# A change to a kernel

A Trainium2 kernel in raw Bass. Each change is traced through the code before it is run; then its result is given, and at the end why.

## The inputs

The reference program's inputs, by name, type and shape:

~~~text
x: float32 [16, 64, 256]
ctx_1024: float32 [16, 256, 256]
L0_xattn_Wq: float32 [256, 256]
L0_xattn_Wk: float32 [256, 256]
L0_xattn_Wv: float32 [256, 256]
L0_xattn_Wo: float32 [256, 256]
L0_xattn_pre_g: float32 [256]
L0_xattn_pre_b: float32 [256]
L0_xattn_ln_g: float32 [256]
L0_xattn_ln_b: float32 [256]
L0_attn_W_qkv: float32 [256, 768]
L0_attn_b_qkv: float32 [768]
L0_attn_W_out: float32 [256, 256]
L0_attn_b_out: float32 [256]
L0_ffn_Wg: float32 [256, 8]
L0_ffn_W1: float32 [8, 256, 1024]
L0_ffn_b1: float32 [8, 1024]
L0_ffn_W2: float32 [8, 1024, 256]
L0_ffn_b2: float32 [8, 256]
~~~

## The kernel

This version passes the check below. Parts that the changes do not touch are left out, as marked.

~~~python
import numpy as np
import concourse.bass as bass
from concourse import mybir
from contextlib import ExitStack
FP32 = mybir.dt.float32
ALU = mybir.AluOpType
ACT = mybir.ActivationFunctionType
AX = mybir.AxisListType
P = 128
B, SQ, D = 16, 64, 256
SK = 256
PAIRS = B // 2
DK = D // P
XH, XD = 8, 32
EPS = 1e-5
CLIP = 10000.0
XSCALE = 1.0 / 16.0
E, FF, CAP = 8, 1024, 256
NT = PAIRS
AH, AD = 16, 16
ASCALE = 0.25
MASKED = -1e30
BF16 = mybir.dt.bfloat16
I32 = mybir.dt.int32
U32 = mybir.dt.uint32
FC = FF // P
SHIFTS = [26, 22, 18, 14, 10, 6, 2, 0]
ROUTE = {name: k + 1 for k, name in enumerate(
    ("lead", "gt_bf", "eq_bf", "eqok", "sel_bf", "slot"))}
SW_ALL = 16 * 6
ACONST = 22
FCONST = 1
def build(nc, t, h_dram, out):
    ctx = ExitStack()
    with ctx:
        def sb(name, shape, dt=FP32):
            return ctx.enter_context(nc.sbuf_tensor(name, shape, dt))
        def sem(name):
            return ctx.enter_context(nc.semaphore(name))
        def at_least(engine, s, value, start=0):
            if not isinstance(value, int) or value > 0:
                engine.wait_ge(s, value + start)
        def alone(engine):
            engine.sem_inc(passed, 1)
        bank = [ctx.enter_context(nc.psum_tensor(f"bank{i}", [P, 512], FP32)) for i in range(8)]
        wq, wk, wv, wo = (sb(n, [P, DK, D]) for n in ("wq", "wk", "wv", "wo"))
        preg, preb = sb("preg", [P, DK]), sb("preb", [P, DK])
        lng, lnb = sb("lng", [P, D]), sb("lnb", [P, D])
        ident = sb("ident", [P, P])
        minus_half = sb("minus_half", [P, 8])
        x = sb("x", [P, PAIRS, D])
        x_base = sb("x_base", [P, PAIRS, D])
        wo_out = sb("wo_out", [P, PAIRS, D])
        x_stats, x_mv = sb("x_stats", [P, PAIRS, 6]), sb("x_mv", [P, PAIRS, 2])
        x_r2 = sb("x_r2", [P, PAIRS])
        x_negmean, x_r, x_v, x_rr = (sb(n, [P, PAIRS]) for n in ("x_negmean", "x_r", "x_v", "x_rr"))
        shared = sb("shared", [P, 8, 1024])
        ctxT = [shared[:, u, :].rearrange("p (c n) -> p c n", c=DK) for u in range(2)]
        ctxN = [shared[:, 2 + u, :].rearrange("p (k n) -> p k n", k=4) for u in range(2)]
# ... lines 60 to 63 left out
        c_veps = sb("c_veps", [P, 4])
        c_rstd = sb("c_rstd", [P, 4])
        zT = shared[:, 6, :].rearrange("p (c n) -> p c n", c=DK)
        zq = sb("zq", [P, D])
        zqT = sb("zqT", [P, DK, P])
        kT = shared[:, 7, :].rearrange("p (c n) -> p c n", c=2)
        bdq = sb("bdq", [P, 2, 4, P])
        v1 = [sb(f"v1_{u}", [P, 4, XH, XD + 1]) for u in range(2)]
        mx, tmx, nmx = sb("mx", [P, XH]), sb("tmx", [P, XH]), sb("nmx", [P, XH])
        nlo, elo = sb("nlo", [P, XH]), sb("elo", [P, XH])
        prob = sb("prob", [P, XH, SK])
        probT = sb("probT", [P, XH, 2, P])
        rsum = sb("rsum", [P, XH, 1])
        o_n = sb("o_n", [P, D])
        o_stats, o_mv = sb("o_stats", [P, 6]), sb("o_mv", [P, 2])
        o_negmean, o_veps, o_rstd = sb("o_negmean", [P, 1]), sb("o_veps", [P, 1]), sb("o_rstd", [P, 1])
        zo, ong, on = sb("zo", [P, D]), sb("ong", [P, D]), sb("on", [P, D])
        onT = sb("onT", [P, DK, P])
        sw = sb("sw", [P, 3, DK, D])
        swo = sb("swo", [P, DK, D])
        bqk = sb("bqk", [P, 2, 2])
        bv, bo = sb("bv", [P, D]), sb("bo", [P, D])
        head_rows = sb("head_rows", [P, 8, SQ])
        causal = sb("causal", [P, 8, SQ], BF16)
        rep_id = sb("rep_id", [P, P], BF16)
        x2, x2b = sb("x2", [P, NT, D]), sb("x2b", [P, NT, D])
        a_stats, a_mv = sb("a_stats", [P, 6]), sb("a_mv", [P, 2])
        a_negmean, a_veps, a_rstd = sb("a_negmean", [P, 1]), sb("a_veps", [P, 1]), sb("a_rstd", [P, 1])
        z1, z1T = sb("z1", [P, D]), sb("z1T", [P, DK, P])
        sqT = sb("sqT", [P, 2, P])
        bdk = sb("bdk", [P, 2, 2, 8, SQ])
        vbd = [sb(f"vbd{u}", [P, 2, 8, 2, AD + 1]) for u in range(2)]
        amx = sb("amx", [P, AH, 1])
        aprob = sb("aprob", [P, AH, SQ])
        aprobT = sb("aprobT", [P, 8, P])
        asum = sb("asum", [P, AH, 1])
        ao, aoT = sb("ao", [P, D]), sb("aoT", [P, DK, P])
        x3 = [sb(f"x3_{u}", [P, D]) for u in range(2)]
        f_stats, f_mv = sb("f_stats", [P, 6]), sb("f_mv", [P, 2])
        f_negmean, f_veps, f_rstd = sb("f_negmean", [P, 1]), sb("f_veps", [P, 1]), sb("f_rstd", [P, 1])
        hh = [sb(f"hh{u}", [P, D]) for u in range(2)]
# ... lines 105 to 129 left out
        token = [sb(f"token{u}", [P, 2]) for u in range(2)]
        g_part = sb("g_part", [P, 2])
        g_slot = [sb(f"g_slot{u}", [P, 2]) for u in range(2)]
        tok = [[sb(f"tok{u}_{q}", [P, 1], U32) for q in range(2)] for u in range(2)]
        tok_out = [[sb(f"tok_out{u}_{q}", [P, 1], U32) for q in range(2)] for u in range(2)]
        ex = [[sb(f"ex{u}_{q}", [P, D]) for q in range(2)] for u in range(2)]
        exT = sb("exT", [P, DK, CAP])
        w1 = [shared[:, 4 * u:4 * u + 2, :].rearrange("p c n -> p (c n)").rearrange("p (c n) -> p c n", c=DK) for u in range(2)]
        w2 = [shared[:, 4 * u + 2:4 * u + 4, :].rearrange("p c n -> p (c n)").rearrange("p (c n) -> p c n", c=FC) for u in range(2)]
        b1 = sb("b1", [P, E, FC])
        b2 = [sb(f"b2_{u}", [P, D]) for u in range(2)]
        hid = sb("hid", [P, FC, CAP])
        yb = sb("yb", [P, 2, D])
        y = [[sb(f"y{u}_{q}", [P, D]) for q in range(2)] for u in range(2)]
        S = [bank[0], bank[1]]
        R = [bank[2], bank[3]]
        PT = [bank[4], bank[5]]
        O = bank[6][:, 0:XH * (XD + 1)].rearrange("p (h e) -> p h e", h=XH)
# ... lines 148 to 171 left out
        aoT_mm, aoT_set, ap_mm, x3_step, fr_set, h_set, hT_mm, hT_set, lg_mm, lg_set = (sem(n) for n in (
            "aoT_mm", "aoT_set", "ap_mm", "x3_step", "fr_set", "h_set", "hT_mm", "hT_set", "lg_mm", "lg_set"))
        x3_out = [sem(f"x3_out{u}") for u in range(2)]
        h_out = [sem(f"h_out{u}") for u in range(2)]
        fconst_set, shift_step = sem("fconst_set"), sem("shift_step")
        b1_in = sem("b1_in")
        w_ffn_in = [sem(f"w_ffn_in{u}") for u in range(2)]
        gate_set, row_mm, wg_set, base_step = sem("gate_set"), sem("row_mm"), sem("wg_set"), sem("base_step")
        search_step, votes_mm = sem("search_step"), sem("votes_mm")
        route_step, lim_mm, tie_mm, slot_mm, info_set = sem("route_step"), sem("lim_mm"), sem("tie_mm"), sem("slot_mm"), sem("info_set")
        hot_set, found_mm, found_step, exT_mm, exT_set = (sem(n) for n in (
            "hot_set", "found_mm", "found_step", "exT_mm", "exT_set"))
        ex_in = [[sem(f"ex_in{u}_{q}") for q in range(2)] for u in range(2)]
        y_out = [sem(f"y_out{q}") for q in range(2)]
        gate_col_set, info_step, zero_set = sem("gate_col_set"), sem("info_step"), sem("zero_set")
        up_mm, hid_set, down_mm, y_step = (sem(n) for n in ("up_mm", "hid_set", "down_mm", "y_step"))
        AO = bank[6][:, 0:AH * (AD + 1)].rearrange("p (h e) -> p h e", h=AH)
        LG = bank[6][:, 3 * P:4 * P]
        X = bank[7]
        passed, half_set = sem("passed"), sem("half_set")
        block = ctx.enter_context(nc.Block())
        def schedule(step, loop, after={}):
            for n in range(2):
                step(n, n % 2, n + 1, True, n > 0, True, False)
                after.get(n, lambda: None)()
            with loop(1, 3) as i:
                step(2 * i, 0, i + 1, True, True, True, True)
                step(2 * i + 1, 1, i + 2, True, True, True, True)
            after.get(NT - 3, lambda: None)()
            for n in range(NT - 2, NT):
                step(n, n % 2, (n + 1) // 2 + 1, n < NT - 1, True, False, True)
                after.get(n, lambda: None)()
        @block.sync
        def _(sp):
# ... lines 206 to 221 left out
            sp.dma_start(x[:, 0:1, :], x_pairs[:, 0:1, :]).then_inc(x0_in, 16)
            sp.dma_start(wv[:, :, :], t["wv"].rearrange("(c p) n -> p c n", p=P)).then_inc(wv_in, 16)
            load_pair(0, 0)
            sp.dma_start(x[:, 1:PAIRS, :], x_pairs[:, 1:PAIRS, :]).then_inc(x_in, 16)
            for w, n in ((wk, "wk"), (wq, "wq"), (wo, "wo")):
                sp.dma_start(w[:, :, :], t[n].rearrange("(c p) n -> p c n", p=P)).then_inc(w_in, 16)
            for w, n in ((preg, "preg"), (preb, "preb")):
                sp.dma_start(w[:, :], t[n]).then_inc(w_in, 16)
            for w, n in ((lng, "lng"), (lnb, "lnb")):
                sp.dma_start(w[:, :], t[n].rearrange("(a n) -> a n", a=1).to_broadcast([P, D])).then_inc(w_in, 16)
            load_pair(1, 1)
            with sp.Fori(0, 3) as i:
# ... lines 234 to 237 left out
            sp.dma_start(wg[:, :, :], t["wg"].rearrange("(c p) n -> p c n", p=P)).then_inc(sw_in, 16)
            sp.dma_start(bqk[:, :, :], t["bqk"]).then_inc(sw_in, 16)
            for w, n in ((bv, "bv"), (bo, "bo")):
                sp.dma_start(w[:, :], t[n].rearrange("(a n) -> a n", a=1).to_broadcast([P, D])).then_inc(sw_in, 16)
            sp.dma_start(b1[:, :, :], t["b1"]).then_inc(b1_in, 16)
            def load_expert(e, u):
                at_least(sp, y_step, 4 * (e - 1))
                alone(sp)
                sp.dma_start(w1[u][:, :, :], t["w1"][bass.ds(e, 1), :, :].rearrange("a (c p) n -> p (a c) n", p=P)).then_inc(w_ffn_in[u], 16)
                sp.dma_start(w2[u][:, :, :], t["w2"][bass.ds(e, 1), :, :].rearrange("a (c p) n -> p (a c) n", p=P)).then_inc(w_ffn_in[u], 16)
                sp.dma_start(b2[u][:, :], t["b2"][bass.ds(e, 1), :].to_broadcast([P, D])).then_inc(w_ffn_in[u], 16)
            sp.wait_ge(pv_mm, NT)
            load_expert(0, 0)
            load_expert(1, 1)
            with sp.Fori(0, NT // 2) as i:
                for u in range(2):
                    n = 2 * i + u
                    sp.wait_ge(x3_step, 4 * n + 1)
                    alone(sp)
                    sp.dma_start(out[bass.ds(n * P, P), :], x3[u][:, :]).then_inc(x3_out[u], 16)
                    sp.wait_ge(h_set, n + 1)
                    alone(sp)
                    sp.dma_start(h_dram[bass.ds(n * P, P), :], hh[u][:, :]).then_inc(h_out[u], 16)
            with sp.Fori(1, 4) as i:
                load_expert(2 * i, 0)
# ... lines 263 to 265 left out
        W_ALL = 16 * 7
        @block.tensor
        def _(pe):
            pe.sem_inc(onT_mm, 1)
            mm, tr = nc.tensor.matmul, nc.tensor.transpose
            def keys_values(m, u, half):
                for k in range(2):
                    kt = 2 * half + k
                    for c in range(DK):
                        last = mm(R[half][:, k * D:(k + 1) * D], ctxT[u][:, c, kt * P:(kt + 1) * P], wv[:, c, :],
                                  start=(c == 0), stop=(c == DK - 1))
                last.then_inc(v_mm, 1)
            def z_transpose(m, u):
                pe.wait_ge(z_set, m + 1)
                for c in range(DK):
                    for k in range(4):
                        last = tr(R[c][:, k * P:(k + 1) * P], zN[u][:, k, c * P:(c + 1) * P], ident[:, :])
                    last.then_inc(zT_mm, 1)
            def zq_transpose(m):
                pe.wait_ge(zq_set, m + 1)
                for c in range(DK):
                    last = tr(X[:, c * P:(c + 1) * P], zq[:, c * P:(c + 1) * P], ident[:, :])
                last.then_inc(zqT_mm, 1)
            def key_project(m, g):
                pe.wait_ge(zTa_set, m + 1)
                pe.wait_ge(zTv_set, m + 1)
                pe.wait_ge(v_set, 2 * m + g + 1)
                for c in range(DK):
                    last = mm(R[g][:, :], wk[:, c, g * P:(g + 1) * P], zT[:, c, :], start=(c == 0), stop=(c == DK - 1))
                last.then_inc(k_mm, 1)
# ... lines 296 to 303 left out
            def out_transpose(n):
                pe.wait_ge(on_set, n + 1)
                for c in range(DK):
                    last = tr(X[:, D + c * P:D + (c + 1) * P], on[:, c * P:(c + 1) * P], ident[:, :])
                last.then_inc(onT_mm, 1)
            def out_project(n, to):
                pe.wait_ge(onT_set, n + 1)
                for c in range(DK):
                    last = mm(to[:, 0:D], onT[:, c, :], wo[:, c, :], start=(c == 0), stop=(c == DK - 1))
                last.then_inc(wo_mm, 1)
# ... lines 314 to 402 left out
            def xattn_last():
                pe.wait_ge(wo_set, NT)
                out_transpose(NT - 1)
                out_project(NT - 1, X)
# ... lines 407 to 416 left out
            def z1_transpose(m):
                pe.wait_ge(z1_set, m + 1)
                at_least(pe, av_set, m)
                for c in range(DK):
                    last = tr(R[0][:, c * P:(c + 1) * P], z1[:, c * P:(c + 1) * P], ident[:, :])
                last.then_inc(z1T_mm, 1)
# ... lines 423 to 430 left out
            def v_project(m):
                for b in range(2):
                    for c in range(DK):
                        for r in range(2):
                            last = mm(R[0][64 * r:64 * r + 64, b * D:(b + 1) * D], z1T[:, c, 64 * b:64 * b + 64],
                                      sw[:, 2, c, :], start=(c == 0), stop=(c == DK - 1))
                last.then_inc(av_mm, 1)
# ... lines 438 to 446 left out
            def ao_project(n):
                pe.wait_ge(aoT_set, n + 1)
                for c in range(DK):
                    last = mm(X[:, 0:D], aoT[:, c, :], swo[:, c, :], start=(c == 0), stop=(c == DK - 1))
                last.then_inc(ap_mm, 1)
            def h_transpose(n, u):
                pe.wait_ge(h_set, n + 1)
                pe.wait_ge(bdk_set, min(n + 3, NT) if isinstance(n, int) else n + 3)
                for c in range(DK):
                    last = tr(R[1][:, c * P:(c + 1) * P], hh[u][:, c * P:(c + 1) * P], ident[:, :])
                last.then_inc(hT_mm, 1)
            def gate_logits(n, norms):
                pe.wait_ge(hT_set, n + 1 + 1)
                at_least(pe, ao_step, 2 * norms)
                at_least(pe, lg_set, n, 1)
                for c in range(DK):
                    last = mm(LG, wg_rep[:, c, :, :], hT[:, c, :], start=(c == 0), stop=(c == DK - 1))
                last.then_inc(lg_mm, 1)
# ... lines 465 to 472 left out
            def prob_transpose_attn(n, g):
                pe.wait_ge(aexp_set, 2 * n + g + 1)
                at_least(pe, apT_set, 2 * n)
                for k in range(4):
                    last = tr(PT[g][:, k * P:(k + 1) * P], aprob[:, 8 * g + 2 * k:8 * g + 2 * k + 2, :], ident[:, :])
                last.then_inc(apT_mm, 1)
# ... lines 479 to 501 left out
            def attn_last():
                ao_transpose(NT - 1)
                h_transpose(NT - 2, 0)
                ao_project(NT - 1)
                gate_logits(NT - 2, NT)
                h_transpose(NT - 1, 1)
                gate_logits(NT - 1, NT)
# ... lines 509 to 521 left out
            pe.wait_ge(route_step, ROUTE["lead"])
            mm(X[:, 0:E], ones_f[:, :], lead[:, :], start=True, stop=True).then_inc(lim_mm, 1)
            def marked(to, marks, start, stop):
                mm(to, upto_bf[:, :], marks[:, :, :], start=start, stop=False)
                for k in range(NT - 1):
                    last = mm(to[:, (k + 1) * E:NT * E], ones_bf[:, :],
                              marks[:, k:k + 1, :].to_broadcast([P, NT - 1 - k, E]), start=False,
                              stop=(stop and k == NT - 2))
                return last
# ... lines 531 to 534 left out
            pe.wait_ge(route_step, ROUTE["eq_bf"])
            marked(R[0][:, 0:NT * E], eq_bf, False, True).then_inc(tie_mm, 1)
            pe.wait_ge(route_step, ROUTE["sel_bf"])
            marked(R[1][:, 0:NT * E], sel_bf, True, True).then_inc(slot_mm, 1)
            def slots(e):
                pe.wait_ge(hot_set, e + 1)
                at_least(pe, found_step, 4 * e - 3)
                for q in range(2):
                    for k in range(NT):
                        last = mm(X[:, 8 * q:8 * q + 5], hot[:, k, q * P:(q + 1) * P],
                                  info[:, bass.ds(e, 1), k, :], start=(k == 0), stop=(k == NT - 1))
                last.then_inc(found_mm, 1)
            def ex_transpose(e, u, turn):
                for q in range(2):
                    pe.wait_ge(ex_in[u][q], 16 * turn)
                    for c in range(DK):
                        last = tr(bank[6][:, c * CAP + q * P:c * CAP + (q + 1) * P], ex[u][q][:, c * P:(c + 1) * P],
                                  ident[:, :])
                last.then_inc(exT_mm, 1)
            def up(e, u, fs):
                for f in fs:
                    if f % 2 == 0:
                        at_least(pe, hid_set, 8 * e - 6 + f)
                    for c in range(DK):
                        last = mm(bank[f // 2][:, (f % 2) * CAP:(f % 2 + 1) * CAP], w1[u][:, c, f * P:(f + 1) * P],
                                  exT[:, c, :], start=(c == 0), stop=(c == DK - 1))
                    if f % 2 == 1:
                        last.then_inc(up_mm, 1)
            def down(e, u, q):
                at_least(pe, y_step, 4 * e - 3 + 2 * q)
                for f in range(FC):
                    if q == 0:
                        pe.wait_ge(hid_set, FC * e + f + 1)
                    last = mm(bank[4 + q][:, 0:D], hid[:, f, q * P:(q + 1) * P], w2[u][:, f, :],
                              start=(f == 0), stop=(f == FC - 1))
                last.then_inc(down_mm, 1)
            def ffn_step(e, u, load, more, post, ahead, second):
                turn = load - u
                pe.wait_ge(exT_set, e + 1)
                pe.wait_ge(w_ffn_in[u], 48 * turn)
                up(e, u, range(0, 2))
                if more:
                    slots(e + 1)
                up(e, u, range(2, 8))
                down(e, u, 0)
                if more:
                    ex_transpose(e + 1, 1 - u, turn + u)
                down(e, u, 1)
# ... lines 583 to 587 left out
        def _(dve):
            dve.sem_inc(lg_set, 1)
            v = nc.vector
            def link(ins, s, value, apart=False):
                ins.then_inc(s, 1)
                dve.wait_ge(s, value)
                if apart:
                    alone(dve)
            def ctx_stats(m, u, load):
                dve.wait_ge(ctxN_in[u], 16 * load)
                at_least(dve, z_set, m)
                for k in range(4):
# ... lines 600 to 606 left out
            def query(m):
                at_least(dve, zqT_mm, m)
                v.tensor_scalar(zq[:, :], x[:, bass.ds(m, 1), :], x_negmean[:, bass.ds(m, 1)], x_rr[:, bass.ds(m, 1)],
                                ALU.add, ALU.mult).then_inc(zq_set, 1)
            def evac_z(m):
                dve.wait_ge(zT_mm, 2 * m + 2)
                v.tensor_scalar(zT[:, 1, :], R[1][:, :], preg[:, 1:2], preb[:, 1:2], ALU.mult, ALU.add).then_inc(zTv_set, 1)
            def evac_q(m):
                dve.wait_ge(q_mm, m + 1)
                for j in range(4):
                    last = v.tensor_copy(bdq[32 * j:32 * j + 32, :, j, :],
                                         X[32 * j:32 * j + 32, 0:D].rearrange("p (g n) -> p g n", g=2))
                last.then_inc(q_set, 1)
            def row_max(n, p):
                dve.wait_ge(s_mm, 4 * n + p + 1)
                h = slice(2 * p, 2 * p + 2)
                link(v.tensor_scalar(prob[:, h, :], S[p % 2][:, :].rearrange("p (j k) -> p j k", j=2),
                                     CLIP / XSCALE, -CLIP / XSCALE, ALU.min, ALU.max), max_step, 12 * n + 3 * p + 1)
                link(v.reduce_max(mx[:, h], prob[:, h, :], AX.X), max_step, 12 * n + 3 * p + 2)
                v.tensor_scalar(nmx[:, h], mx[:, h], -XSCALE, None, ALU.mult).then_inc(max_step, 1)
            def evac_probT(n, p):
                dve.wait_ge(pT_mm, 4 * n + p + 1)
                v.tensor_copy(probT[:, 2 * p:2 * p + 2, :, :],
                              PT[0][:, :].rearrange("p (j k n) -> p j k n", j=2, k=2)).then_inc(pT_setv, 1)
            def evac_onT(n):
                dve.wait_ge(onT_mm, n + 1 + 1)
                v.tensor_copy(onT[:, :, :], X[:, D:2 * D].rearrange("p (c n) -> p c n", c=DK)).then_inc(onT_set, 1)
            def z_out(n):
                dve.wait_ge(ro_set, n + 1)
                v.tensor_scalar(zo[:, :], o_n[:, :], o_negmean[:, :], o_rstd[:, :], ALU.add, ALU.mult).then_inc(zo_set, 1)
# ... lines 637 to 706 left out
            def z_attn(m):
                dve.wait_ge(ar_set, m + 1)
                v.tensor_scalar(z1[:, :], x2[:, bass.ds(m, 1), :], a_negmean[:, :], a_rstd[:, :],
                                ALU.add, ALU.mult).then_inc(z1_set, 1)
            def attn_max(n, g):
                dve.wait_ge(as_mm, 2 * n + g + 1)
                hs = slice(8 * g, 8 * g + 8)
                grid = S[g][:, :].rearrange("p (h k) -> p h k", h=8)
                link(v.reduce_max(amx[:, hs, :], grid, AX.X), amax_step, 4 * n + 2 * g + 1)
                v.tensor_tensor(aprob[:, hs, :], grid, amx[:, hs, :].to_broadcast([P, 8, SQ]),
                                ALU.subtract).then_inc(amax_step, 1)
# ... lines 718 to 736 left out
            def attn_norm(n):
                dve.wait_ge(apv_mm, n + 1)
                link(v.reciprocal(asum[:, :, :], AO[:, :, AD:AD + 1]), ao_step, 2 * n + 1)
                v.tensor_tensor(ao[:, :].rearrange("p (h e) -> p h e", h=AH), AO[:, :, 0:AD],
                                asum[:, :, :].to_broadcast([P, AH, AD]), ALU.mult).then_inc(ao_step, 1)
# ... lines 742 to 752 left out
            def z_ffn(n, u, sent):
                dve.wait_ge(fr_set, n + 1)
                at_least(dve, h_out[u], 16 * sent, 16)
                v.tensor_scalar(hh[u][:, :], x3[u][:, :], f_negmean[:, :], f_rstd[:, :], ALU.add, ALU.mult).then_inc(h_set, 1)
            def keep_logits(n):
                dve.wait_ge(lg_mm, n + 1)
                v.tensor_copy(gate_row[:, bass.ds(n * P, P)], LG).then_inc(lg_set, 1)
# ... lines 760 to 785 left out
            def attn_last():
                z_ffn(NT - 2, 0, 3)
                attn_residual(NT - 1, 1, 3)
                keep_logits(NT - 2)
                z_ffn(NT - 1, 1, 3)
# ... lines 791 to 822 left out
            def route(ins, name):
                link(ins, route_step, ROUTE[name])
# ... lines 825 to 837 left out
            def one_hot(e):
                for k in range(NT):
                    last = v.tensor_scalar(hot[:, k, :], slot_ids[:, :], slot[:, k, bass.ds(e, 1)], None, ALU.is_equal)
                last.then_inc(hot_set, 1)
            def find(e, u):
                dve.wait_ge(found_mm, e + 1)
                link(v.tensor_copy(found[:, :, :], X[:, 0:16].rearrange("p (q c) -> p q c", q=2)[:, :, 0:5]),
                     found_step, 4 * e + 1)
                for q in range(2):
                    last = v.tensor_tensor(tok[u][q][:, :], found[:, q, 0:1], found[:, q, 1:2], ALU.add)
                last.then_inc(found_step, 1)
                v.tensor_tensor(token[u][:, :], found[:, :, 0], found[:, :, 1], ALU.add)
                link(v.tensor_tensor(g_part[:, :], found[:, :, 2], found[:, :, 3], ALU.add), found_step, 4 * e + 3)
                v.tensor_tensor(g_slot[u][:, :], g_part[:, :], found[:, :, 4], ALU.add).then_inc(found_step, 1)
            def evac_exT(e):
                dve.wait_ge(exT_mm, e + 1)
                v.tensor_copy(exT[:, :, :], bank[6][:, :].rearrange("p (c n) -> p c n", c=DK)).then_inc(exT_set, 1)
            def expert_out(e, u, q):
                at_least(dve, y_out[q], 16 * (e - 1))
                if not isinstance(e, int) or e > 1:
                    alone(dve)
                v.tensor_copy(tok_out[u][q][:, :], token[u][:, q:q + 1])
                dve.wait_ge(down_mm, 2 * e + q + 1)
                link(v.tensor_tensor(yb[:, q, :], bank[4 + q][:, 0:D], b2[u][:, :], ALU.add), y_step, 4 * e + 2 * q + 1)
                v.tensor_scalar(y[u][q][:, :], yb[:, q, :], g_slot[u][:, q:q + 1], None, ALU.mult).then_inc(y_step, 1)
            def ffn_step(e, u, load, more, post, ahead, second):
                if more:
                    find(e + 1, 1 - u)
                if ahead:
                    one_hot(e + 2)
                dve.wait_ge(w_ffn_in[u], 48 * (load - u))
                expert_out(e, u, 0)
                if more:
                    evac_exT(e + 1)
                expert_out(e, u, 1)
            one_hot(0)
            dve.wait_ge(info_set, 1)
            find(0, 0)
            one_hot(1)
            evac_exT(0)
            schedule(ffn_step, dve.Fori)
        @block.scalar
        def _(act):
# ... lines 881 to 883 left out
            def exps(n, p):
                act.wait_ge(max_step, 12 * n + 3 * p + 3)
                for j in range(2):
                    h = 2 * p + j
                    last = a.activation(prob[:, h, :], prob[:, h, :], ACT.Exp,
                                        bias=nmx[:, h:h + 1], scale=XSCALE)
                last.then_inc(exp_set, 1)
            def evac_v(m, u, half):
                act.wait_ge(v_mm, 2 * m + half + 1)
                at_least(act, pv_mm, m - 1)
                a.copy(v1[u][:, 2 * half:2 * half + 2, :, 0:XD],
                       R[half][:, :].rearrange("p (k h e) -> p k h e", k=2, h=XH)).then_inc(v_set, 1)
            def evac_k(m, g):
                act.wait_ge(k_mm, 2 * m + g + 1)
                a.copy(kT[:, g, :], R[g][:, :]).then_inc(k_set, 1)
            def evac_z(m):
                act.wait_ge(zT_mm, 2 * m + 1)
                a.activation(zT[:, 0, :], R[0][:, :], ACT.Identity, bias=preb[:, 0:1], scale=preg[:, 0:1]).then_inc(zTa_set, 1)
                act.wait_ge(zqT_mm, m + 1)
                for c in range(DK):
                    last = a.activation(zqT[:, c, :], X[:, c * P:(c + 1) * P], ACT.Identity, bias=preb[:, c:c + 1],
                                        scale=preg[:, c:c + 1])
                last.then_inc(zqT_set, 1)
            def evac_probT(n, p):
                act.wait_ge(pT_mm, 4 * n + p + 1)
                a.copy(probT[:, 2 * p:2 * p + 2, :, :],
                       PT[1][:, :].rearrange("p (j k n) -> p j k n", j=2, k=2)).then_inc(pT_seta, 1)
            def evac_wo(n, bank_):
                act.wait_ge(wo_mm, n + 1)
                a.copy(wo_out[:, bass.ds(n, 1), :], bank_[:, 0:D].rearrange("p (a n) -> p a n", a=1)).then_inc(wo_set, 1)
            def xattn_first():
                evac_v(0, 0, 0)
                evac_v(0, 0, 1)
                act.wait_ge(w_in, W_ALL)
                evac_z(0)
                evac_k(0, 0)
                evac_k(0, 1)
# ... lines 921 to 944 left out
            def gelus(first, last_):
                act.wait_ge(wo_set, last_ + 1)
                for n in range(first, last_):
                    a.activation(wo_out[:, n, :], wo_out[:, n, :], ACT.Gelu).then_inc(gelu_set, 1)
            def evac_z1T(m):
                act.wait_ge(z1T_mm, m + 1)
                a.copy(z1T[:, :, :], R[0][:, 0:D].rearrange("p (c n) -> p c n", c=DK)).then_inc(z1T_set, 1)
            def evac_sq(m):
                act.wait_ge(qk_mm, m + 1)
                for g in range(2):
                    last = a.activation(sqT[:, g, :], R[1][:, g * P:(g + 1) * P], ACT.Identity, bias=bqk[:, 0, g:g + 1])
                last.then_inc(sqT_set, 1)
            def attn_exp(n, g):
                act.wait_ge(amax_step, 4 * n + 2 * g + 2)
                hs = slice(8 * g, 8 * g + 8)
                a.activation(aprob[:, hs, :], aprob[:, hs, :], ACT.Exp, scale=ASCALE).then_inc(aexp_set, 1)
            def evac_aoT(n):
                act.wait_ge(aoT_mm, n + 1)
                a.copy(aoT[:, :, :], X[:, 0:D].rearrange("p (c n) -> p c n", c=DK)).then_inc(aoT_set, 1)
            def evac_hT(n):
                act.wait_ge(hT_mm, n + 1)
                a.copy(hT[:, :, :], R[1][:, 0:D].rearrange("p (c n) -> p c n", c=DK)).then_inc(hT_set, 1)
            def evac_aprobT(n, g):
                act.wait_ge(apT_mm, 2 * n + g + 1)
                a.copy(aprobT[:, 4 * g:4 * g + 4, :], PT[g][:, :].rearrange("p (k n) -> p k n", k=4)).then_inc(apT_set, 1)
            def attn_step(n, u, load, proj, post, ahead, second):
                if second:
                    evac_hT(n - 2)
# ... lines 973 to 982 left out
            def attn_last():
                act.wait_ge(lg_set, NT - 2 + 1)
                a.activation(gate_row[:, 0:(NT - 2) * P], gate_row[:, 0:(NT - 2) * P], ACT.Sigmoid)
                act.sem_inc(passed, 1)
                evac_aoT(NT - 1)
                evac_hT(NT - 2)
                evac_hT(NT - 1)
# ... lines 990 to 994 left out
            upper = gate_row[:, :].bitcast(BF16).rearrange("p (n h) -> p n h", h=2)[:, :, 1]
            act.wait_ge(lg_set, NT - 1 + 1)
            a.activation(gate_row[:, (NT - 2) * P:(NT - 1) * P], gate_row[:, (NT - 2) * P:(NT - 1) * P],
                         ACT.Sigmoid).then_inc(gate_set, 1)
            act.wait_ge(gate_set, 1)
            a.copy(gate_hi[:, 0:(NT - 1) * P], upper[:, 0:(NT - 1) * P])
            act.wait_ge(lg_mm, NT)
            a.activation(gate_row[:, (NT - 1) * P:NT * P], LG, ACT.Sigmoid).then_inc(gate_set, 1)
            act.wait_ge(gate_set, 2)
            a.copy(gate_hi[:, (NT - 1) * P:NT * P], upper[:, (NT - 1) * P:NT * P]).then_inc(gate_set, 1)
            act.wait_ge(b1_in, 16)
            with act.Fori(0, E) as e:
                for f in range(FC):
                    if f % 2 == 0:
                        act.wait_ge(up_mm, 4 * e + f // 2 + 1)
                    a.activation(hid[:, f, :], bank[f // 2][:, (f % 2) * CAP:(f % 2 + 1) * CAP], ACT.Gelu,
                                 bias=b1[:, bass.ds(e, 1), f]).then_inc(hid_set, 1)
        @block.gpsimd
        def _(pool):
            g = nc.gpsimd
            g.memset(minus_half[:, :], -0.5).then_inc(half_set, 1)
            aconst = [0]
            def link(ins, s, value):
                ins.then_inc(s, 1)
                pool.wait_ge(s, value)
            def z_ctx(m, u):
                pool.wait_ge(cstat_set, m + 1)
                link(g.tensor_tensor(c_rstd[:, :], c_veps[:, :], minus_half[:, 0:4], ALU.pow), p_step, m + 1)
                at_least(pool, zT_mm, 2 * m - 2)
# ... lines 1024 to 1028 left out
            def rstd_out(n):
                pool.wait_ge(o_step, 5 * n + 5)
                g.tensor_tensor(o_rstd[:, :], o_veps[:, :], minus_half[:, 0:1], ALU.pow).then_inc(ro_set, 1)
            def norm_out(n):
                pool.wait_ge(zo_set, n + 1)
                at_least(pool, onT_mm, n, 1)
                link(g.tensor_tensor(ong[:, :], zo[:, :], lng[:, :], ALU.mult), on_step, n + 1)
                link(g.tensor_tensor(on[:, :], ong[:, :], lnb[:, :], ALU.add), on_set, n + 1)
                g.tensor_tensor(x_base[:, bass.ds(n, 1), :], x[:, bass.ds(n, 1), :],
                                on[:, :].rearrange("p (a n) -> p a n", a=1), ALU.add).then_inc(xb_set, 1)
            def query_rstd(first, last_, turn):
                pool.wait_ge(x_step, 3 * turn + 3)
                done = 5 * turn
                c = slice(first, last_)
# ... lines 1043 to 1063 left out
                def fill(buf, value):
                    g.memset(buf, value).then_inc(aconst_set, 1)
                    aconst[0] += 1
                    pool.wait_ge(aconst_set, aconst[0])
                def pick(buf, compare, base_, pattern, channel, value):
                    g.affine_select(out=buf, in_=buf, compare_op=compare, fill=value, base=base_, pattern=pattern,
                                    channel_multiplier=channel).then_inc(aconst_set, 1)
                    aconst[0] += 1
                    pool.wait_ge(aconst_set, aconst[0])
# ... lines 1073 to 1110 left out
            def link_pow(dst, src, ready, value, done):
                pool.wait_ge(ready, value)
                g.tensor_tensor(dst[:, :], src[:, :], minus_half[:, 0:1], ALU.pow).then_inc(done, 1)
            def bias_residual(m):
                g.tensor_tensor(x2b[:, bass.ds(m, 1), :], x2[:, bass.ds(m, 1), :],
                                bo[:, :].rearrange("p (a n) -> p a n", a=1), ALU.add).then_inc(x2b_set, 1)
            def attn_step(n, u, load, proj, post, ahead, second):
                if ahead:
                    link_pow(a_rstd, a_veps, a_step, 4 * n + 12, ar_set)
                    bias_residual(n + 2)
                if post:
                    link_pow(f_rstd, f_veps, x3_step, 4 * n, fr_set)
            def attn_last():
                link_pow(f_rstd, f_veps, x3_step, 4 * NT, fr_set)
# ... lines 1125 to 1130 left out
            def part(ins, value):
                link(ins, info_step, value)
            pool.wait_ge(gate_col_set, 1)
            view = info[:, :, :, :].rearrange("p e t c -> p t e c")
            part(g.tensor_copy(view[:, :, :, 2], gate[:, :, :]), 1)
            part(g.tensor_tensor(g_rest[:, :, :], gate[:, :, :], view[:, :, :, 2], ALU.subtract), 2)
            part(g.tensor_copy(view[:, :, :, 3], g_rest[:, :, :]), 3)
            g.tensor_tensor(view[:, :, :, 4], g_rest[:, :, :], view[:, :, :, 3], ALU.subtract).then_inc(info_set, 1)
            def gather(e, u):
                pool.wait_ge(found_step, 4 * e + 2)
                at_least(pool, exT_mm, e - 1)
                alone(pool)
                for q in range(2):
                    g.indirect_dma_start(ex[u][q][:, :], None, h_dram[:, :],
                                         bass.IndirectOffsetOnAxis(ap=tok[u][q][:, :], axis=0)).then_inc(ex_in[u][q], 16)
            def scatter(e, u):
                for q in range(2):
                    at_least(pool, y_out[q], 16 * e)
                for q in range(2):
                    pool.wait_ge(y_step, 4 * e + 2 * q + 2)
                    alone(pool)
                    g.indirect_dma_start(out[:, :], bass.IndirectOffsetOnAxis(ap=tok_out[u][q][:, :], axis=0), y[u][q][:, :],
                                         None, compute_op=ALU.add).then_inc(y_out[q], 16)
            for u in range(2):
                pool.wait_ge(h_out[u], 16 * NT // 2 + 16)
                pool.wait_ge(x3_out[u], 16 * NT // 2 + 16)
            gather(0, 0)
            gather(1, 1)
            scatter(0, 0)
            with pool.Fori(0, 3) as i:
                gather(2 * i + 2, 0)
                scatter(2 * i + 1, 1)
                gather(2 * i + 3, 1)
                scatter(2 * i + 2, 0)
            scatter(7, 1)
def kernel(**inputs):
    import numpy as _np
    import concourse.bacc as _bacc
    from concourse import mybir as _mybir
    from concourse.bass_utils import run_bass_kernel_spmd as _run
    a = {k: _np.asarray(v) for k, v in inputs.items()}
    ctx = a["ctx_1024"].reshape(B * SK, D)
    heads = a["L0_attn_W_qkv"].reshape(D, AH, 3, AD)
    head_b = a["L0_attn_b_qkv"].reshape(AH, 3, AD)
    laid = {
        "x": a["x"].reshape(B * SQ, D), "ctx": ctx, "ctxT": ctx.T,
        "wq": a["L0_xattn_Wq"], "wk": a["L0_xattn_Wk"], "wv": a["L0_xattn_Wv"], "wo": a["L0_xattn_Wo"],
        "preg": a["L0_xattn_pre_g"].reshape(DK, P).T, "preb": a["L0_xattn_pre_b"].reshape(DK, P).T,
        "lng": a["L0_xattn_ln_g"], "lnb": a["L0_xattn_ln_b"],
        "sw": heads.transpose(2, 0, 1, 3).reshape(3, D, D), "swo": a["L0_attn_W_out"],
        "bqk": head_b.transpose(1, 0, 2).reshape(3, 2, P)[:2].transpose(2, 0, 1),
        "bv": head_b[:, 2].reshape(D), "bo": a["L0_attn_b_out"],
        "wg": a["L0_ffn_Wg"], "w1": a["L0_ffn_W1"], "w2": a["L0_ffn_W2"],
        "b1": a["L0_ffn_b1"].reshape(E, FC, P).transpose(2, 0, 1), "b2": a["L0_ffn_b2"],
    }
    nc = _bacc.Bacc("TRN2", target_bir_lowering=False, num_devices=1)
    arrays, t = {}, {}
    for name, arr in laid.items():
        arr = _np.ascontiguousarray(arr)
        arrays[f"in_{name}"] = arr
        t[name] = nc.dram_tensor(f"in_{name}", arr.shape, _mybir.dt.from_np(arr.dtype), kind="ExternalInput").ap()
    h_dram = nc.dram_tensor("h_dram", (B * SQ, D), FP32, kind="Internal").ap()
    out = nc.dram_tensor("out_0", (B * SQ, D), FP32, kind="ExternalOutput").ap()
    build(nc, t, h_dram, out)
    r = _run(nc, [arrays], core_ids=[0])
    return r.results[0]["out_0"].reshape(B, SQ, D)
~~~

## The check

Each version is built for the chip and then run in the instruction-level simulator with its race detector on. The run must end, and the outputs must be finite and agree with the reference within bounds. A version can fail by a data race, a semaphore race, a deadlock, NaN or inf, wrong values, a read of memory that it has not written, or a refusal by the build. The simulator fills memory that was never written with NaN and refuses most reads of bytes that still belong to an earlier tile.

## Change 1, to the kernel above

~~~diff
--- before.py
+++ after.py
@@ -21,6 +21,7 @@
 ASCALE = 0.25
 MASKED = -1e30
 BF16 = mybir.dt.bfloat16
+F32R = mybir.dt.float32r
 I32 = mybir.dt.int32
 U32 = mybir.dt.uint32
 FC = FF // P
@@ -43,14 +44,21 @@
         def alone(engine):
             engine.sem_inc(passed, 1)
         bank = [ctx.enter_context(nc.psum_tensor(f"bank{i}", [P, 512], FP32)) for i in range(8)]
-        wq, wk, wv, wo = (sb(n, [P, DK, D]) for n in ("wq", "wk", "wv", "wo"))
         preg, preb = sb("preg", [P, DK]), sb("preb", [P, DK])
         lng, lnb = sb("lng", [P, D]), sb("lnb", [P, D])
         ident = sb("ident", [P, P])
         minus_half = sb("minus_half", [P, 8])
-        x = sb("x", [P, PAIRS, D])
-        x_base = sb("x_base", [P, PAIRS, D])
-        wo_out = sb("wo_out", [P, PAIRS, D])
+        with ExitStack() as early:
+            def first(name, shape):
+                return early.enter_context(nc.sbuf_tensor(name, shape, FP32))
+            arena = first("arena", [P, 9, 2048])
+            wq, wk, wv, wo = (first(n, [P, DK, D]) for n in ("wq", "wk", "wv", "wo"))
+            bdq = first("bdq", [P, 2, 4, P])
+        w1_h, w1_l, w2_h, w2_l = ([sb(f"w{k}_{u}", [P, c, 2048 // c], F32R) for u in range(2)]
+                                  for k, c in (("1_h", DK), ("1_l", DK), ("2_h", FC), ("2_l", FC)))
+        hid = sb("hid", [P, FC, CAP])
+        hid_h, hid_l = (sb(n, [P, FC, CAP], F32R) for n in ("hid_h", "hid_l"))
+        x, x_base, wo_out = (arena[:, k, :].rearrange("p (n d) -> p n d", n=PAIRS) for k in range(3))
         x_stats, x_mv = sb("x_stats", [P, PAIRS, 6]), sb("x_mv", [P, PAIRS, 2])
         x_r2 = sb("x_r2", [P, PAIRS])
         x_negmean, x_r, x_v, x_rr = (sb(n, [P, PAIRS]) for n in ("x_negmean", "x_r", "x_v", "x_rr"))
@@ -67,12 +75,11 @@
         zq = sb("zq", [P, D])
         zqT = sb("zqT", [P, DK, P])
         kT = shared[:, 7, :].rearrange("p (c n) -> p c n", c=2)
-        bdq = sb("bdq", [P, 2, 4, P])
         v1 = [sb(f"v1_{u}", [P, 4, XH, XD + 1]) for u in range(2)]
         mx, tmx, nmx = sb("mx", [P, XH]), sb("tmx", [P, XH]), sb("nmx", [P, XH])
         nlo, elo = sb("nlo", [P, XH]), sb("elo", [P, XH])
-        prob = sb("prob", [P, XH, SK])
-        probT = sb("probT", [P, XH, 2, P])
+        prob = arena[:, 5, :].rearrange("p (h k) -> p h k", h=XH)
+        probT = arena[:, 6, :].rearrange("p (h k n) -> p h k n", h=XH, k=2)
         rsum = sb("rsum", [P, XH, 1])
         o_n = sb("o_n", [P, D])
         o_stats, o_mv = sb("o_stats", [P, 6]), sb("o_mv", [P, 2])
@@ -86,16 +93,16 @@
         head_rows = sb("head_rows", [P, 8, SQ])
         causal = sb("causal", [P, 8, SQ], BF16)
         rep_id = sb("rep_id", [P, P], BF16)
-        x2, x2b = sb("x2", [P, NT, D]), sb("x2b", [P, NT, D])
+        x2, x2b = (arena[:, k, :].rearrange("p (n d) -> p n d", n=NT) for k in (3, 4))
         a_stats, a_mv = sb("a_stats", [P, 6]), sb("a_mv", [P, 2])
         a_negmean, a_veps, a_rstd = sb("a_negmean", [P, 1]), sb("a_veps", [P, 1]), sb("a_rstd", [P, 1])
         z1, z1T = sb("z1", [P, D]), sb("z1T", [P, DK, P])
         sqT = sb("sqT", [P, 2, P])
-        bdk = sb("bdk", [P, 2, 2, 8, SQ])
+        bdk = arena[:, 7, :].rearrange("p (g b h k) -> p g b h k", g=2, b=2, h=8)
         vbd = [sb(f"vbd{u}", [P, 2, 8, 2, AD + 1]) for u in range(2)]
         amx = sb("amx", [P, AH, 1])
-        aprob = sb("aprob", [P, AH, SQ])
-        aprobT = sb("aprobT", [P, 8, P])
+        aprob = arena[:, 8, 0:1024].rearrange("p (h k) -> p h k", h=AH)
+        aprobT = arena[:, 8, 1024:2048].rearrange("p (k n) -> p k n", k=8)
         asum = sb("asum", [P, AH, 1])
         ao, aoT = sb("ao", [P, D]), sb("aoT", [P, DK, P])
         x3 = [sb(f"x3_{u}", [P, D]) for u in range(2)]
@@ -133,12 +140,11 @@
         tok = [[sb(f"tok{u}_{q}", [P, 1], U32) for q in range(2)] for u in range(2)]
         tok_out = [[sb(f"tok_out{u}_{q}", [P, 1], U32) for q in range(2)] for u in range(2)]
         ex = [[sb(f"ex{u}_{q}", [P, D]) for q in range(2)] for u in range(2)]
-        exT = sb("exT", [P, DK, CAP])
+        exT_h, exT_l = (sb(n, [P, DK, CAP], F32R) for n in ("exT_h", "exT_l"))
         w1 = [shared[:, 4 * u:4 * u + 2, :].rearrange("p c n -> p (c n)").rearrange("p (c n) -> p c n", c=DK) for u in range(2)]
         w2 = [shared[:, 4 * u + 2:4 * u + 4, :].rearrange("p c n -> p (c n)").rearrange("p (c n) -> p c n", c=FC) for u in range(2)]
         b1 = sb("b1", [P, E, FC])
         b2 = [sb(f"b2_{u}", [P, D]) for u in range(2)]
-        hid = sb("hid", [P, FC, CAP])
         yb = sb("yb", [P, 2, D])
         y = [[sb(f"y{u}_{q}", [P, D]) for q in range(2)] for u in range(2)]
         S = [bank[0], bank[1]]
@@ -176,6 +182,9 @@
         fconst_set, shift_step = sem("fconst_set"), sem("shift_step")
         b1_in = sem("b1_in")
         w_ffn_in = [sem(f"w_ffn_in{u}") for u in range(2)]
+        b2_in = [sem(f"b2_in{u}") for u in range(2)]
+        w1h_set, w1l_set, w2h_set, w2l_set, hidh_set, hidl_set, exh_set = (sem(n) for n in (
+            "w1h_set", "w1l_set", "w2h_set", "w2l_set", "hidh_set", "hidl_set", "exh_set"))
         gate_set, row_mm, wg_set, base_step = sem("gate_set"), sem("row_mm"), sem("wg_set"), sem("base_step")
         search_step, votes_mm = sem("search_step"), sem("votes_mm")
         route_step, lim_mm, tie_mm, slot_mm, info_set = sem("route_step"), sem("lim_mm"), sem("tie_mm"), sem("slot_mm"), sem("info_set")
@@ -241,11 +250,15 @@
                 sp.dma_start(w[:, :], t[n].rearrange("(a n) -> a n", a=1).to_broadcast([P, D])).then_inc(sw_in, 16)
             sp.dma_start(b1[:, :, :], t["b1"]).then_inc(b1_in, 16)
             def load_expert(e, u):
+                at_least(sp, w1l_set, e - 1)
+                alone(sp)
+                sp.dma_start(w1[u][:, :, :], t["w1"][bass.ds(e, 1), :, :].rearrange("a (c p) n -> p (a c) n", p=P)).then_inc(w_ffn_in[u], 16)
+                at_least(sp, w2l_set, e - 1)
+                alone(sp)
+                sp.dma_start(w2[u][:, :, :], t["w2"][bass.ds(e, 1), :, :].rearrange("a (c p) n -> p (a c) n", p=P)).then_inc(w_ffn_in[u], 16)
                 at_least(sp, y_step, 4 * (e - 1))
                 alone(sp)
-                sp.dma_start(w1[u][:, :, :], t["w1"][bass.ds(e, 1), :, :].rearrange("a (c p) n -> p (a c) n", p=P)).then_inc(w_ffn_in[u], 16)
-                sp.dma_start(w2[u][:, :, :], t["w2"][bass.ds(e, 1), :, :].rearrange("a (c p) n -> p (a c) n", p=P)).then_inc(w_ffn_in[u], 16)
-                sp.dma_start(b2[u][:, :], t["b2"][bass.ds(e, 1), :].to_broadcast([P, D])).then_inc(w_ffn_in[u], 16)
+                sp.dma_start(b2[u][:, :], t["b2"][bass.ds(e, 1), :].to_broadcast([P, D])).then_inc(b2_in[u], 16)
             sp.wait_ge(pv_mm, NT)
             load_expert(0, 0)
             load_expert(1, 1)
@@ -555,23 +568,30 @@
                 for f in fs:
                     if f % 2 == 0:
                         at_least(pe, hid_set, 8 * e - 6 + f)
+                    to = bank[f // 2][:, (f % 2) * CAP:(f % 2 + 1) * CAP]
+                    cols = slice(f * P, (f + 1) * P)
                     for c in range(DK):
-                        last = mm(bank[f // 2][:, (f % 2) * CAP:(f % 2 + 1) * CAP], w1[u][:, c, f * P:(f + 1) * P],
-                                  exT[:, c, :], start=(c == 0), stop=(c == DK - 1))
+                        mm(to, w1_h[u][:, c, cols], exT_h[:, c, :], start=(c == 0), stop=False)
+                        mm(to, w1_h[u][:, c, cols], exT_l[:, c, :], start=False, stop=False)
+                        last = mm(to, w1_l[u][:, c, cols], exT_h[:, c, :], start=False, stop=(c == DK - 1))
                     if f % 2 == 1:
                         last.then_inc(up_mm, 1)
             def down(e, u, q):
                 at_least(pe, y_step, 4 * e - 3 + 2 * q)
+                pe.wait_ge(w2l_set, e + 1)
+                to = bank[4 + q][:, 0:D]
+                cols = slice(q * P, (q + 1) * P)
                 for f in range(FC):
-                    if q == 0:
-                        pe.wait_ge(hid_set, FC * e + f + 1)
-                    last = mm(bank[4 + q][:, 0:D], hid[:, f, q * P:(q + 1) * P], w2[u][:, f, :],
-                              start=(f == 0), stop=(f == FC - 1))
+                    if q == 0 and f % 2 == 0:
+                        pe.wait_ge(hidl_set, FC // 2 * e + f // 2 + 1)
+                    mm(to, hid_h[:, f, cols], w2_h[u][:, f, :], start=(f == 0), stop=False)
+                    mm(to, hid_h[:, f, cols], w2_l[u][:, f, :], start=False, stop=False)
+                    last = mm(to, hid_l[:, f, cols], w2_h[u][:, f, :], start=False, stop=(f == FC - 1))
                 last.then_inc(down_mm, 1)
             def ffn_step(e, u, load, more, post, ahead, second):
                 turn = load - u
                 pe.wait_ge(exT_set, e + 1)
-                pe.wait_ge(w_ffn_in[u], 48 * turn)
+                pe.wait_ge(w1l_set, e + 1)
                 up(e, u, range(0, 2))
                 if more:
                     slots(e + 1)
@@ -851,7 +871,21 @@
                 v.tensor_tensor(g_slot[u][:, :], g_part[:, :], found[:, :, 4], ALU.add).then_inc(found_step, 1)
             def evac_exT(e):
                 dve.wait_ge(exT_mm, e + 1)
-                v.tensor_copy(exT[:, :, :], bank[6][:, :].rearrange("p (c n) -> p c n", c=DK)).then_inc(exT_set, 1)
+                rows = bank[6][:, :].rearrange("p (c n) -> p c n", c=DK)
+                link(v.tensor_copy(exT_h[:, :, :], rows), exh_set, e + 1)
+                v.tensor_tensor(exT_l[:, :, :], rows, exT_h[:, :, :].bitcast(FP32), ALU.subtract).then_inc(exT_set, 1)
+            def hid_low(e, pairs):
+                for k in pairs:
+                    dve.wait_ge(hidh_set, FC // 2 * e + k + 1)
+                    fs = slice(2 * k, 2 * k + 2)
+                    v.tensor_tensor(hid_l[:, fs, :], hid[:, fs, :], hid_h[:, fs, :].bitcast(FP32),
+                                    ALU.subtract).then_inc(hidl_set, 1)
+            def w1_high(e, u, turn):
+                dve.wait_ge(w_ffn_in[u], 32 * turn)
+                v.tensor_copy(w1_h[u][:, :, :], w1[u][:, :, :]).then_inc(w1h_set, 1)
+            def w2_low(e, u):
+                dve.wait_ge(w2h_set, e + 1)
+                v.tensor_tensor(w2_l[u][:, :, :], w2[u][:, :, :], w2_h[u][:, :, :].bitcast(FP32), ALU.subtract).then_inc(w2l_set, 1)
             def expert_out(e, u, q):
                 at_least(dve, y_out[q], 16 * (e - 1))
                 if not isinstance(e, int) or e > 1:
@@ -862,14 +896,20 @@
                 v.tensor_scalar(y[u][q][:, :], yb[:, q, :], g_slot[u][:, q:q + 1], None, ALU.mult).then_inc(y_step, 1)
             def ffn_step(e, u, load, more, post, ahead, second):
                 if more:
+                    w1_high(e + 1, 1 - u, load)
+                hid_low(e, (0, 1))
+                if more:
                     find(e + 1, 1 - u)
                 if ahead:
                     one_hot(e + 2)
-                dve.wait_ge(w_ffn_in[u], 48 * (load - u))
+                hid_low(e, (2, 3))
+                dve.wait_ge(b2_in[u], 16 * (load - u))
                 expert_out(e, u, 0)
                 if more:
                     evac_exT(e + 1)
                 expert_out(e, u, 1)
+                if more:
+                    w2_low(e + 1, 1 - u)
             one_hot(0)
             dve.wait_ge(info_set, 1)
             find(0, 0)
@@ -1002,13 +1042,26 @@
             a.activation(gate_row[:, (NT - 1) * P:NT * P], LG, ACT.Sigmoid).then_inc(gate_set, 1)
             act.wait_ge(gate_set, 2)
             a.copy(gate_hi[:, (NT - 1) * P:NT * P], upper[:, (NT - 1) * P:NT * P]).then_inc(gate_set, 1)
+            act.wait_ge(x3_step, 4 * NT)
+            act.wait_ge(w_ffn_in[0], 32)
+            a.copy(w1_h[0][:, :, :], w1[0][:, :, :]).then_inc(w1h_set, 1)
+            a.copy(w2_h[0][:, :, :], w2[0][:, :, :]).then_inc(w2h_set, 1)
             act.wait_ge(b1_in, 16)
-            with act.Fori(0, E) as e:
+            def ffn_step(e, u, load, more, post, ahead, second):
                 for f in range(FC):
                     if f % 2 == 0:
                         act.wait_ge(up_mm, 4 * e + f // 2 + 1)
-                    a.activation(hid[:, f, :], bank[f // 2][:, (f % 2) * CAP:(f % 2 + 1) * CAP], ACT.Gelu,
-                                 bias=b1[:, bass.ds(e, 1), f]).then_inc(hid_set, 1)
+                    features = bank[f // 2][:, (f % 2) * CAP:(f % 2 + 1) * CAP]
+                    bias = b1[:, bass.ds(e, 1), f]
+                    a.activation(hid[:, f, :], features, ACT.Gelu, bias=bias)
+                    last = a.activation(hid_h[:, f, :], features, ACT.Gelu, bias=bias)
+                    last.then_inc(hid_set, 1)
+                    if f % 2 == 1:
+                        act.sem_inc(hidh_set, 1)
+                if more:
+                    act.wait_ge(w_ffn_in[1 - u], 32 * load)
+                    a.copy(w2_h[1 - u][:, :, :], w2[1 - u][:, :, :]).then_inc(w2h_set, 1)
+            schedule(ffn_step, act.Fori)
         @block.gpsimd
         def _(pool):
             g = nc.gpsimd
@@ -1151,18 +1204,27 @@
                     alone(pool)
                     g.indirect_dma_start(out[:, :], bass.IndirectOffsetOnAxis(ap=tok_out[u][q][:, :], axis=0), y[u][q][:, :],
                                          None, compute_op=ALU.add).then_inc(y_out[q], 16)
+            def w1_low(e, u, quarters):
+                pool.wait_ge(w1h_set, e + 1)
+                for k in quarters:
+                    cols = slice(k * FF // 4, (k + 1) * FF // 4)
+                    last = g.tensor_tensor(w1_l[u][:, :, cols], w1[u][:, :, cols], w1_h[u][:, :, cols].bitcast(FP32),
+                                           ALU.subtract)
+                return last
+            w1_low(0, 0, range(4)).then_inc(w1l_set, 1)
+            pool.wait_ge(w2h_set, 1)
+            g.tensor_tensor(w2_l[0][:, :, :], w2[0][:, :, :], w2_h[0][:, :, :].bitcast(FP32), ALU.subtract).then_inc(w2l_set, 1)
             for u in range(2):
                 pool.wait_ge(h_out[u], 16 * NT // 2 + 16)
                 pool.wait_ge(x3_out[u], 16 * NT // 2 + 16)
             gather(0, 0)
-            gather(1, 1)
-            scatter(0, 0)
-            with pool.Fori(0, 3) as i:
-                gather(2 * i + 2, 0)
-                scatter(2 * i + 1, 1)
-                gather(2 * i + 3, 1)
-                scatter(2 * i + 2, 0)
-            scatter(7, 1)
+            def ffn_step(e, u, load, more, post, ahead, second):
+                if more:
+                    w1_low(e + 1, 1 - u, (0, 1))
+                    gather(e + 1, 1 - u)
+                    w1_low(e + 1, 1 - u, (2, 3)).then_inc(w1l_set, 1)
+                scatter(e, u)
+            schedule(ffn_step, pool.Fori)
 def kernel(**inputs):
     import numpy as _np
     import concourse.bacc as _bacc
~~~

### Trace

1. The hunks, in order.
 - `F32R` dtype is added.
 - `arena` [P, 9, 2048], the four attention weights and `bdq` are allocated in an inner `ExitStack`. After it closes come `w1_h`, `w1_l`, `w2_h`, `w2_l` (two each), `hid`, `hid_h`, `hid_l`. `x`, `x_base`, `wo_out` become arena views 0 to 2.
 - `bdq` is removed from its old place; `prob` and `probT` become views 5 and 6.
 - `x2`, `x2b`, `bdk`, `aprob`, `aprobT` become views 3, 4, 7, 8.
 - `exT` becomes `exT_h`/`exT_l`; the old `hid` goes.
 - New semaphores: `b2_in`, `w1h_set`, `w1l_set`, `w2h_set`, `w2l_set`, `hidh_set`, `hidl_set`, `exh_set`.
 - SP: `load_expert` gates w1, w2 and b2 separately.
 - PE: three-term matmuls in `up` and `down`, with new waits.
 - DVE: `evac_exT`, `hid_low`, `w1_high`, `w2_low` and the step order.
 - ACT: high copies, two Gelus per feature, `act.sem_inc(hidh_set, 1)`.
 - Pool: `w1_low`, the expert-0 `w2_l`, gather and scatter under `schedule`.

2. Space. The arena is 9 × 8192 = 73728 bytes per partition. It replaces 24576 (x, x_base, wo_out), 16384 (prob, probT), 16384 (x2, x2b), 8192 (bdk) and 8192 (aprob, aprobT), the same sum. The early group is 73728 + 8192 + 4096 = 86016; the later group at the same base is 8 × 8192 + 3 × 8192 = 90112. With exT doubled the new total is 94208, against 96256 before (arena parts, 8192, 4096, 8192 for hid, 2048 for exT). It shrinks by 2048.

3. Does the overlay clobber live data? In allocation order w1_h0 lies on x, w1_h1 on x_base, w1_l0 on wo_out, w1_l1 on x2, w2_h0 on x2b, w2_h1 on prob, w2_l0 on probT, w2_l1 on bdk, hid on aprob/aprobT, hid_h on wq..wo, and hid_l on bdq and 4096 bytes beyond. The first writer is ACT after `act.wait_ge(x3_step, 4 * NT)`. The last x3 depends on the last attention projection, so the printed PE readers and x2/x2b are behind it. Pool follows through `w1h_set` and `w2h_set`; DVE's writes come after `evac_exT(0)`, which depends on Pool's gather. Aliases in left-out lines 60 to 63 and 105 to 129 cannot be checked.

4. Operands. Each matmul pairs float32r with float32r into FP32 banks. Low parts are FP32 minus a same-size bitcast. Pool reads only SBUF. `evac_exT` has one PSUM input, `rows`, and one SBUF input; every new tensor starts at partition 0. Nothing here is illegal by a printed rule; the Trainium skill does not say whether Pool may write float32r.

5. Loads. Expert 2's w1 waits `w1l_set` ≥ 1, its w2 waits `w2l_set` ≥ 1, its b2 waits `y_step` ≥ 4. These are the last readers of expert 0 in that buffer, since each low part follows its high copy. The `w_ffn_in` counts: e=0 passes load 1, so expert 1 waits 32; e=1 passes load 2, so expert 2 waits 64; e=6 passes load 4, so expert 7 waits 128. Could w1 of turn 2 stand in for w2 of turn 1? It is issued only after `w1l_set`, which follows a wait of 32 on both loads. `b2_in` waits 16 × (load − u): 16 at e=0 and e=1, 64 at e=7. These agree.

6. Mixed incrementers. `w1h_set` gets its first count from ACT and later ones from DVE. DVE's first is in step 0, after `evac_exT(0)`, which follows PE's transpose, which follows `gather(0, 0)`, issued after Pool waited `w1h_set` ≥ 1. So the counts are ordered. `w2l_set` gets Pool's first and DVE's second; DVE's follows `expert_out(0, 1)`, which follows `down`, which waited `w2l_set` ≥ 1. Ordered too.

7. Buffer reuse in a middle step, e=3, u=1. DVE `w1_high(4, 0)` rewrites w1_h[0], last read by `up(2)`; DVE passed `expert_out(2, 1)` with `down_mm` ≥ 6, after those matmuls. Pool's `w1_low(4)` waits `w1h_set` ≥ 5, behind that. ACT's w2_h[0] copy comes after `up_mm` of expert 3, behind `down(2)` on PE. `w2_low(4)` comes after `down(3)`. exT_h is rewritten after `exT_mm` ≥ 5, behind `up(3)`. All hold.

8. Deadlock? At e=0: `w1_high(1)` needs 32 on w_ffn_in[1], issued before the loop. `hid_low(0, (0, 1))` needs four features from `up`; PE's `slots(1)` between needs `hot_set` 2 and `found_step` 1, both given before. `find(1)` follows `slots(1)`, Pool's `gather(1)` follows `find(1)`, `ex_transpose(1)` follows `down(0, 0)`, which needs `hidl_set` and `w2l_set` 1. At e=7 `more` is false and nothing waits for expert 8. No cycle appears.

9. The hid handover. ACT writes `a.activation(hid[:, f, :], ...)`, then `last = a.activation(hid_h[:, f, :], ...)` with `last.then_inc(hid_set, 1)`. For odd f comes `act.sem_inc(hidh_set, 1)`, a separate instruction attached to no activation. DVE's `hid_low` waits `hidh_set` ≥ 4e + k + 1 and reads `hid[:, fs, :]` and `hid_h[:, fs, :]`. Does `hidh_set` say that the Gelus have finished? The Trainium skill's page "PSUM — Partial Sum Buffer" classes semaphore operations as sequencer-only: the sequencer waits for earlier instructions to be dispatched, not completed, so an increment attached to the producing instruction is a completion signal, and a stand-alone one that only follows it in program order is not.

10. First trip, e=0. ACT passes `up_mm` ≥ 1 and queues four Gelus for f=0 and f=1; the sequencer then raises `hidh_set` to 1 while they may still be running. DVE, having done `w1_high(1)`, passes `hidh_set` ≥ 1 and subtracts over hid and hid_h features 0 and 1. Another route of order? DVE has no wait on `hid_set`; that semaphore is waited on by PE's `up` for the next expert (8e − 6 + f). `found_mm`, which comes later anyway, depends on `slots`, not on ACT. In a late trip, k=3, f=7, `hidh_set` becomes 4e + 4 right after the last Gelus are dispatched, and `hid_low` is the next reader. The pair ACT write, DVE read is unordered each time.

11. PE inherits the gap: `down` waits `hidl_set` and reads hid_h, which ACT's completion reaches by no other increment. Bank reuse is sound, because `hid_set` sits on the second Gelu of each feature and ScalarE's queue is FIFO: `up(e)` with f=0 waits 8e − 6, the two features of bank 0 in expert e − 1.

12. Weighing. Space, overlay, loads, counts and waiting cycles close in the printed code. The one fault is `act.sem_inc(hidh_set, 1)` standing for completion of the Gelus that DVE reads. Stale hid bytes could also spoil values or bring NaN, but the race detector would meet the unordered access first. The remaining uncertainty is whether the simulator lets a stand-alone increment run ahead of ScalarE's work. The forecast is a data race on hid and hid_h in `hid_low`.

Verdict before the run: it fails with a data race (chance of passing: 24 in 100).

### Result

The version read memory that it had not written, or went out of bounds.

~~~text
RuntimeError: Attempt to read data for sbuf tensor hid (id: 26) accessed memory that's potentially conflicting with
  - arena (line 53, 
~~~

## Trying a fix

Steps 9 and 10 found it: the message's `hid` read is the one in `hid_low`, let through by the detached `hidh_set` increment. Until the Gelus land, those bytes are still `arena` plane 8, as step 3 computed. The message is cut after "line 53,".

~~~diff
--- before.py
+++ after.py
@@ -184,6 +184,6 @@
         w_ffn_in = [sem(f"w_ffn_in{u}") for u in range(2)]
         b2_in = [sem(f"b2_in{u}") for u in range(2)]
-        w1h_set, w1l_set, w2h_set, w2l_set, hidh_set, hidl_set, exh_set = (sem(n) for n in (
-            "w1h_set", "w1l_set", "w2h_set", "w2l_set", "hidh_set", "hidl_set", "exh_set"))
+        w1h_set, w1l_set, w2h_set, w2l_set, hidl_set, exh_set = (sem(n) for n in (
+            "w1h_set", "w1l_set", "w2h_set", "w2l_set", "hidl_set", "exh_set"))
         gate_set, row_mm, wg_set, base_step = sem("gate_set"), sem("row_mm"), sem("wg_set"), sem("base_step")
         search_step, votes_mm = sem("search_step"), sem("votes_mm")
@@ -877,5 +877,5 @@
             def hid_low(e, pairs):
                 for k in pairs:
-                    dve.wait_ge(hidh_set, FC // 2 * e + k + 1)
+                    dve.wait_ge(hid_set, FC * e + 2 * k + 2)
                     fs = slice(2 * k, 2 * k + 2)
                     v.tensor_tensor(hid_l[:, fs, :], hid[:, fs, :], hid_h[:, fs, :].bitcast(FP32),
@@ -1057,6 +1057,4 @@
                     last = a.activation(hid_h[:, f, :], features, ACT.Gelu, bias=bias)
                     last.then_inc(hid_set, 1)
-                    if f % 2 == 1:
-                        act.sem_inc(hidh_set, 1)
                 if more:
                     act.wait_ge(w_ffn_in[1 - u], 32 * load)
~~~

`hid_set` rises with the completed `hid_h` Gelu of each feature, behind the `hid` Gelu in ScalarE's FIFO. Pair k ends at feature 2k + 1, so the count is 8e + 2k + 2: 2 for the first pair, 64 for the last. PE's waits on `hid_set` keep their counts, and no cycle is added because ACT waits only for `up_mm`. The remaining risk is a second fault that this read hid, in later steps or in left-out aliases. Chance of passing: 82 in 100.

The patched version passed the check.

The run confirms that completion increments on `hid_set` clear the refused read; no run tested the removals alone, and the patched version was not run on a chip. The patch cures the fault and keeps the pairwise handover, giving up only `hidh_set`. The forecast's "ACT waits only for `up_mm`" is false: ACT's step also waits for `w_ffn_in[1 - u]`, whose loads never wait on `hid_set` of the same step, so still no cycle. No other printed stand-alone increment publishes data.

## Why change 1 failed

The rule comes from the Trainium skill's page "PSUM — Partial Sum Buffer": an increment is a completion signal when it is attached to the producing engine instruction, or to a drain, which waits for the engine to go idle; a stand-alone increment behind the producer is not. Before the change, PE read `hid` behind `pe.wait_ge(hid_set, FC * e + f + 1)`, a count attached to the Gelu itself, and `hid` lay on no freed tensor.

By that page's rule the fault is real on a chip too: `hid_low` could subtract stale bytes (not run).

The trace in hindsight. Steps 9 and 10 reached the cause, but step 12 forecast the wrong class: "the race detector would meet the unordered access first". That order between two checks was assumed, not derived.

Step 3 had already put hid on `aprob`/`aprobT`, yet rested on "The first writer is ACT after `act.wait_ge(x3_step, 4 * NT)`", taking it that the first access to each overlaid tensor is ordered behind a write. For `hid` that holds only if `hidh_set` means completion, which step 9 denies. Step 10 ran the first trip without asking what those bytes still belonged to. Step 12 then counted the overlay among the things that "close in the printed code", which for hid it did not until the patched version.

Joined, these steps give a first read of `hid` over bytes last written through `arena`. The stated check refuses "most reads of bytes that still belong to an earlier tile", so the refusal could be forecast.

To carry over. When tensors are laid over freed memory, follow the first read of each to an increment that fires only once the write has completed: one attached to the writing instruction, to a later instruction that the same in-order engine completes after it (as the `hid_h` Gelu does for `hid`), or to a drain. A stand-alone semaphore increment that only follows the write in program order does not show that it finished, and the early read may be refused as a read of the old owner's bytes.
